# A change to a kernel

A Trainium2 kernel in Tile for eight cores. Each change is traced through the code before it is run; then its result is given, and at the end why.

## The inputs

From the reference program:

~~~python
kernel_name = 'mk_conv_preact_d2_conv_nhwc768_r2_94e408'
~~~

The reference program's inputs, by name, type and shape, before any split over the cores:

~~~text
x: bfloat16 [4, 32, 32, 384]
L0_conv_in_proj_w: bfloat16 [384, 384]
L0_conv_conv_w: bfloat16 [192, 1, 3, 3]
L0_conv_conv_b: bfloat16 [192]
L0_conv_x_proj_w: bfloat16 [4, 56, 192]
L0_conv_dt_projs_w: bfloat16 [4, 192, 24]
L0_conv_dt_projs_b: bfloat16 [4, 192]
L0_conv_A_logs: bfloat16 [768, 16]
L0_conv_Ds: bfloat16 [768]
L0_conv_out_norm_g: bfloat16 [192]
L0_conv_out_norm_b: bfloat16 [192]
L0_conv_out_proj_w: bfloat16 [384, 192]
L1_conv_w_qkv: bfloat16 [384, 1152]
L1_conv_b_qkv: bfloat16 [1152]
L1_conv_w_proj: bfloat16 [384, 384]
L1_conv_b_proj: bfloat16 [384]
L1_conv_rel_pos_h: bfloat16 [95, 32]
L1_conv_rel_pos_w: bfloat16 [95, 32]
~~~

## The kernel

This version passes the check below. Parts that the changes do not touch are left out, as marked.

~~~python
import ml_dtypes
import numpy as np
import concourse.bass as bass
import concourse.tile as tile
from concourse import mybir
from concourse.libnrt import PhysicalAddress, logical_to_physical_core_id
from concourse.replica_groups import get_dma_mask_from_physical
F32 = mybir.dt.float32
BF = mybir.dt.bfloat16
AF = mybir.ActivationFunctionType
ALU = mybir.AluOpType
AX = mybir.AxisListType
# ... lines 13 to 20 left out
def _np_consts():
# ... lines 22 to 48 left out
    c["ropeq"] = np.stack([co, si], 1).astype(bf)
    c["ropek"] = np.stack([co * sc, si * sc], 1).astype(bf)
# ... lines 51 to 59 left out
def kernel(tc, ins, outs):
    nc = tc.nc
    out = outs[0]
    V, S, G, T, Y = nc.vector, nc.scalar, nc.gpsimd, nc.tensor, nc.sync
# ... lines 64 to 66 left out
    other = (pid + 1) % 2
    from contextlib import ExitStack
    with ExitStack() as es:
        P = es.enter_context(tc.tile_pool(name="pers", bufs=1))
        W = es.enter_context(tc.tile_pool(name="work", bufs=2))
# ... lines 72 to 76 left out
        def big(name):
            return PS.tile([128, 1024], F32, name=name, tag="big", bufs=2)
        def small(name):
            return PS.tile([128, 512], F32, name=name, tag="small", bufs=3)
        def opst(name):
            return PS.tile([128, 512], F32, name=name, tag="ops", bufs=1)
        def mm(o, l, r, start=True, stop=True):
            return T.matmul(o, l, r, start=start, stop=stop)
        xtok = A.tile([128, 8, 384], BF, name="xtok")
        xv = ins["x"][0].rearrange("h w c -> (h w) c").rearrange("(i p) c -> p i c", p=128)
        for i in range(4):
            Y.dma_start(out=xtok[:, 2 * i:2 * i + 2, :], in_=xv[:, 2 * i:2 * i + 2, :])
        ident = P.tile([128, 128], BF, name="ident")
        S.dma_start(out=ident[:], in_=consts["ident"][:])
        grp = P.tile([128, 3, 32], F32, name="grp")
        S.dma_start(out=grp[:], in_=consts["grp"][:])
        grpt = P.tile([32, 384], F32, name="grpt")
        S.dma_start(out=grpt[:], in_=consts["grpt"][:])
# ... lines 95 to 105 left out
        def vec_load(q, nm):
            for s, hv in hs:
                Y.dma_start(out=vecs[:, q, s:s + 1], in_=ins[nm].rearrange("(d o) -> d o", o=1)[bass.ds(hv * 96, 96), :])
        for s, hv in hs:
            Y.dma_start(out=w1[:, s, :, :], in_=wi[bass.ds(hv, 1), :, :, :])
        for s, hv in hs:
            Y.dma_start(out=cw[:, s, :], in_=cwv[bass.ds(hv * 96, 96), :])
        dtw = A.tile([96, 4, 24], BF, name="dtw")
        Y.dma_start(out=dtw[:], in_=ins["L0_conv_dt_projs_w"].rearrange("k d r -> d k r"))
        for s, hv in hs:
            Y.dma_start(out=xpd[:, s, :, :], in_=ins["L0_conv_x_proj_w"].rearrange("k c d -> c k d")[0:24, :, bass.ds(hv * 96, 96)])
        for s, hv in hs:
            Y.dma_start(out=xpw[:, :, s, :], in_=xpv[:, :, bass.ds(hv * 96, 96)])
        vec_load(0, "L0_conv_conv_b")
        dtb = A.tile([96, 4], BF, name="dtb")
        Y.dma_start(out=dtb[:], in_=ins["L0_conv_dt_projs_b"].rearrange("k d -> d k"))
        alog = A.tile([12, 4, 128], BF, name="alog")
        av = ins["L0_conv_A_logs"].rearrange("r n -> (r n)").rearrange("(k h j p) -> h j k p", k=4, h=2, j=12)
        Y.dma_start(out=alog[:], in_=av[bass.ds(half, 1), :, :, :])
        dsk = A.tile([96, 4], BF, name="dsk")
        dsv = ins["L0_conv_Ds"].rearrange("(k d) -> d k", k=4)
        Y.dma_start(out=dsk[:], in_=dsv[bass.ds(half * 96, 96), :])
        for s, hv in hs:
            Y.dma_start(out=wo[:, :, s, :], in_=wov[:, :, bass.ds(hv * 96, 96)])
        sel = P.tile([128, 184], BF, name="sel")
# ... lines 131 to 137 stand in the diff
            m2 = W.tile([128, 3, 1], F32, name="m2")
            V.tensor_tensor(m2[:], mv[:, :, 0:1], mv[:, :, 0:1], ALU.mult)
            V.tensor_tensor(mv[:, :, 1:2], mv[:, :, 1:2], m2[:], ALU.add)
# ... lines 141 to 146 stand in the diff
            V.scalar_tensor_tensor(gs[:, 3:4], gs[:, 1:2], 1e-5, gs[:, 2:3], ALU.add, ALU.subtract)
            G.tensor_tensor(gs[:, 1:2], gs[:, 3:4], mhalf[0:32, 0:1], ALU.pow)
            V.scalar_tensor_tensor(gs[:, 2:3], gs[:, 0:1], -1.0, gs[:, 1:2], ALU.mult, ALU.mult)
# ... lines 150 to 155 stand in the diff
        xT = P.tile([128, 3, 1024], BF, name="xT")
        bs0 = W.tile([128, 3, 2, 6], F32, name="bs")
        for n in range(2):
            for c in range(3):
                pt = small("xps")
                for i in range(4):
                    mm(pt[:, i * 128:(i + 1) * 128], xtok[:, 4 * n + i, c * 128:(c + 1) * 128], ident[:])
                V.bn_stats(bs0[:, c, n, :], pt[:])
                S.copy(xT[:, c, n * 512:(n + 1) * 512], pt[:])
        H2 = (slice(0, 512), slice(512, 1024))
        xn = A.tile([128, 3, 1024], BF, name="xn")
        def warm(n, src):
            for _ in range(n):
                pt = small("warm")
                mm(pt[:], ident[:], src)
        rs0 = group_stats(bs0)
        w1T = A.tile([128, 3, 2, 2, 96], BF, name="w1T")
        for c in range(3):
            pt = small("w1t")
            for g in range(4):
                mm(pt[:, g * 96:(g + 1) * 96], w1[:, g // 2, g % 2, c * 128:(c + 1) * 128], ident[0:96, 0:96])
            S.copy(w1T[:, c, :, :, :], pt[:, 0:384].rearrange("p (a b c) -> p a b c", a=2, b=2))
        dg = A.tile([96, 2, 9, 96], BF, name="dg")
        for s in range(2):
            G.tensor_tensor(dg[:, s, :, :], ident[0:96, 0:96].unsqueeze(1).broadcast_to([96, 9, 96]),
                            cw[:, s, :].unsqueeze(2).broadcast_to([96, 9, 96]), ALU.mult)
        dtT = A.tile([24, 4, 96], BF, name="dtT")
        pt = small("dtt")
        for k in range(4):
            mm(pt[0:24, k * 96:(k + 1) * 96], dtw[:, k, :], ident[0:96, 0:96])
        S.copy(dtT[:], pt[0:24, 0:384].rearrange("p (k d) -> p k d", k=4))
        MT = A.tile([96, 2, 4, 96], BF, name="MT")
        for s in range(2):
            pt = small("mt")
            for k in range(4):
                mm(pt[0:96, k * 96:(k + 1) * 96], xpd[:, s, k, :], dtT[:, k, :])
            S.copy(MT[:, s, :, :], pt[0:96, 0:384].rearrange("p (k d) -> p k d", k=4))
        xpB = C.tile([96, 2, 4, 8, 16], BF, name="xpB")
        xpC = C.tile([96, 2, 4, 8, 16], BF, name="xpC")
        for s in range(2):
            pt = small("xpt")
            for q in range(2):
                mm(pt[0:96, q * 112:(q + 1) * 112], xpw[:, q, s, :], ident[0:112, 0:112])
            pv = pt[0:96, 0:224].rearrange("p (k c) -> p k c", k=4)
            S.copy(xpB[:, s, :, :, :], pv[:, :, 24:40].unsqueeze(2).broadcast_to([96, 4, 8, 16]))
            S.copy(xpC[:, s, :, :, :], pv[:, :, 40:56].unsqueeze(2).broadcast_to([96, 4, 8, 16]))
        Acol = C.tile([128, 48], F32, name="Acol")
        pt = small("alt")
        for k in range(4):
            mm(pt[:, 12 * k:12 * k + 12], alog[:, k, :], ident[0:12, 0:12])
        V.tensor_scalar(Acol[:], pt[:, 0:48], 80.0, None, ALU.min)
        dsum = A.tile([96, 1], F32, name="dsum")
        V.tensor_reduce(dsum[:], dsk[:], AX.X, ALU.add)
        dsd = C.tile([96, 96], BF, name="dsd")
        V.tensor_scalar(dsd[:], ident[0:96, 0:96], dsum[:, 0:1], None, ALU.mult)
        warm(8, xT[:, 2, H2[1]])
        for n in range(2):
            for i in range(3):
                V.tensor_scalar(xn[:, i, H2[n]], xT[:, i, H2[n]], rs0[:, i, 0:1], rs0[:, i, 1:2], ALU.mult, ALU.add)
        woT = P.tile([96, 2, 384], BF, name="woT")
        pad = A.tile([96, 2, 34, 34], BF, name="pad")
        G.memset(pad[:], 0.0)
        xc = C.tile([96, 2, 1024], BF, name="xc")
        xcc = C.tile([96, 2, 1024], BF, name="xcc")
        gsz = P.tile([96, 2, 1024], BF, name="gsz")
        bsz = P.tile([96, 2, 1024], BF, name="bsz")
# ... lines 222 to 224 left out
        def in_proj(s, g, n):
            pt = small(f"ip{g}")
            for c in range(3):
                mm(pt[0:96, :], w1T[:, c, s, g, :], xn[:, c, H2[n]], start=(c == 0), stop=(c == 2))
            return pt
        def bc_rep(k, which, p, eng):
            src = xc if k % 2 == 0 else xcc
            wt, store = ((xpB, Br), (xpC, Cr))[which]
            if p == 0 and k % 2 == 0:
                store[k // 2] = C.tile([128, 2, 2, 512], BF, name="BC"[which] + "r", bufs=2)
            pt = opst(f"bc{k}")
            for s in range(2):
                mm(pt[:], wt[:, s, k, :, :].rearrange("p a b -> p (a b)"), src[:, s, p::2], start=(s == 0), stop=(s == 1))
            if eng is S:
                S.copy(store[k // 2][:, k % 2, p, :], pt[:])
            else:
                V.tensor_copy(store[k // 2][:, k % 2, p, :], pt[:])
        with tc.manual_schedule(engines={mybir.EngineType.Activation}):
            for s in range(2):
                for n in range(2):
# ... lines 245 to 249 left out
                    else:
                        S.copy(dst, sv)
            for s in range(2):
                for n in range(2):
                    pt = small(f"cv{s}")
# ... lines 255 to 257 left out
                    S.activation(xc[:, s, H2[n]], pt[0:96, :], AF.Silu, bias=vecs[:, 0, s:s + 1])
                V.tensor_copy(xcc[:, s, :].rearrange("p (w h) -> p w h", w=32), xc[:, s, :].rearrange("p (h w) -> p w h", w=32))
            for k in range(4):
                src = xc if k % 2 == 0 else xcc
                pt = big(f"dt{k}")
                for p in range(2):
                    for s in range(2):
                        mm(pt[0:96, H2[p]], MT[:, s, k, :], src[:, s, p::2], start=(s == 0), stop=(s == 1))
                S.activation(delta[:, k, :], pt[0:96, :], AF.Softplus, bias=dtb[:, k:k + 1])
                (V if k < 2 else G).tensor_tensor(du[:, k, :].rearrange("p (t m) -> p t m", t=2), delta[:, k, :].rearrange("p (t m) -> p t m", t=2),
                                                   src[:, 0, :].rearrange("p (m t) -> p t m", t=2), ALU.mult)
                if k == 1:
                    for w in range(2):
                        for kk in range(2):
                            for p in range(2):
                                bc_rep(kk, w, p, V)
            S.activation(Acol[:], Acol[:], AF.Exp)
            V.tensor_scalar(Acol[:], Acol[:], -1.0, None, ALU.mult)
        for s in range(2):
            for n in range(2):
                pt = in_proj(s, 1, n)
                V.tensor_copy(gsz[:, s, H2[n]], pt[0:96, :])
        wq = P.tile([128, 3, 1152], BF, name="wq")
        bq = P.tile([128, 2, 6], BF, name="bq")
        wp = P.tile([128, 3, 384], BF, name="wp")
        ropeq = P.tile([128, 2, 512], BF, name="ropeq")
        ropek = P.tile([128, 2, 1024], BF, name="ropek")
        kext = P.tile([128, 12, 1024], BF, name="kext")
        relp = P.tile([64, 2, 4, 32], BF, name="relp")
        bvc = P.tile([128, 3], BF, name="bvc")
        bpr = P.tile([1, 384], BF, name="bpr")
        qext = P.tile([128, 12, 512], BF, name="qext")
        wqs = P.tile([128, 3, 768], BF, name="wqs")
        cen = P.tile([96, 2, 96], BF, name="cen")
        def const_loads():
            D = Y.dma_start
            bqv = ins["L1_conv_b_qkv"]
            vec_load(1, "L0_conv_out_norm_g")
            vec_load(2, "L0_conv_out_norm_b")
            yield
            D(out=cen[:], in_=consts["cen"][:])
            D(out=wp[:], in_=ins["L1_conv_w_proj"].rearrange("(i p) m -> p i m", p=128))
            yield
            for i in range(3):
                D(out=wq[:, i, :], in_=ins["L1_conv_w_qkv"][i * 128:(i + 1) * 128, :])
                yield
            D(out=bq[:, 0, :], in_=bqv[0:768].rearrange("(i p) -> p i", p=128))
            for two in range(2):
                D(out=bq[two:128:2, 1, :], in_=bqv[0:768].rearrange("(i p t) -> t p i", p=64, t=2)[1 - two])
            yield
            D(out=bvc[:], in_=bqv[768:1152].rearrange("(i p) -> p i", p=128))
            D(out=bpr[:], in_=ins["L1_conv_b_proj"].rearrange("(o c) -> o c", o=1))
            yield
            for r in range(4):
                D(out=relp[0:47, 0, r, :], in_=ins["L1_conv_rel_pos_h"][bass.ds(half * 16, 47), :])
                D(out=relp[0:63, 1, r, :], in_=ins["L1_conv_rel_pos_w"][0:63, :])
                if r % 2:
                    yield
            D(out=ropeq[:], in_=consts["ropeq"][:, :, bass.ds(half * 512, 512)])
            yield
            for a in range(2):
                D(out=ropek[:, a, :], in_=consts["ropek"][:, a, :])
                yield
            for hd in range(12):
                D(out=kext[:, hd, :], in_=consts["kstat"][hd % 4])
                yield
                if hd % 2:
                    D(out=qext[:, hd - 1, :], in_=consts["zero"][:])
                    D(out=qext[:, hd, :], in_=consts["zero"][:])
                    yield
        one1 = P.tile([1, 128], BF, name="one1")
        G.memset(one1[:], 1.0)
        onec = P.tile([96, 1], BF, name="onec")
        G.memset(onec[:], 1.0)
        bpv = P.tile([1, 384], BF, name="bpv")
        rt = P.tile([128, 128], BF, name="rt")
        def side_work():
            for s in range(2):
                pt = opst("wot")
                for i in range(3):
# ... lines 338 to 369 stand in the diff
        hb = [C.tile([128, 2, 514], BF, name=f"hb{i}") for i in range(3)]
        for t_ in hb:
            G.memset(t_[:, :, 0:1], 0.0)
            G.memset(t_[:, :, 513:514], 0.0)
        one16 = C.tile([16, 96], BF, name="one16")
        G.memset(one16[:], 1.0)
        yps = big("yps")
        for p in range(2):
            mm(yps[0:96, H2[p]], dsd[:], xc[:, 0, p::2], start=True, stop=False)
        nil = C.tile([16, 512], BF, name="nil")
        G.memset(nil[:], 0.0)
        def y_acc(k, p, lhs, rhs, stop=False):
            if k % 2 == 0:
                mm(yps[0:96, H2[p]], lhs, rhs, start=False, stop=stop)
                return
            rv = rhs.rearrange("p (a b h) -> p b h a", a=16, b=2)
            yv = yps[0:96, :].rearrange("p (b h q a) -> p b q h a", b=2, h=16, q=2)
            for b in range(2):
                mm(yv[:, b, p, :, :], lhs, rv[:, b, :, :], start=False, stop=stop)
# ... lines 389 to 395 stand in the diff
        def where(b):
            dr, j = b // 12, b % 12
            F, L = (0, 1) if dr == 0 else (1, 0)
            return dr, j, F, L
        def load(b):
            dr, j, F, L = where(b)
            dtr = WA.tile([128, 2, 1024], BF, name="dtr", bufs=2)
            dur = WA.tile([128, 2, 1024], BF, name="dur", bufs=2)
            r = slice(8 * j, 8 * j + 8)
            for t_, src in ((dtr, delta), (dur, du)):
                Y.dma_start(out=t_[:], in_=src[r, 2 * dr:2 * dr + 2, :].unsqueeze(1).broadcast_to([8, 16, 2, 1024]))
            st[b] = dict(dtr=dtr, dur=dur)
        def decay(b):
            dr, j, F, L = where(b)
            d = st[b]
            ds = big("dsum")
            for t in range(2):
                for p in range(2):
                    mm(ds[:, H2[t]], spread[:, 128 * j:128 * j + 128], delta[:, 2 * dr + t, H2[p]], start=(p == 0), stop=(p == 1))
            a = WA.tile([128, 2, 2, 512], BF, name="a", bufs=3)
            ap = WA.tile([128, 2, 512], F32, name="ap", bufs=3)
            for t in range(2):
                c = 12 * (2 * dr + t) + j
                S.activation(a[:, t, :, :].rearrange("p a b -> p (a b)"), d["dtr"][:, t, :], AF.Exp, scale=Acol[:, c:c + 1])
            for t in range(2):
                c = 12 * (2 * dr + t) + j
                S.activation(ap[:, t, :], ds[:, H2[t]], AF.Exp, scale=Acol[:, c:c + 1])
            d.update(a=a, ap=ap)
        def inject(b):
# ... lines 425 to 428 left out
            for t in range(2):
                (V if b == 0 else G).tensor_tensor(db[:, t, :, :], dv[:, t, :, :], Br[dr][:, t, :, :], ALU.mult)
            d.update(db=db)
        def fold(b):
# ... lines 433 to 435 left out
            V.tensor_tensor(t1[:], d["a"][:, :, L, :], d["db"][:, :, F, :], ALU.mult)
            bps = []
            for t in range(2):
                bp = small("bp")
                mm(bp[:], ident[:], t1[:, t, :], start=True, stop=False)
                mm(bp[:], ident[:], d["db"][:, t, L, :], start=False, stop=True)
                bps.append(bp)
            d["bp"] = bps
        def cross(b):
# ... lines 445 to 447 left out
            V.tensor_tensor(cfa[:], d["a"][:, :, F, :], Cr[dr][:, :, F, :], ALU.mult)
            d["cfa"] = cfa
        def scan(b):
# ... lines 451 to 453 left out
            for t in range(2):
                o, x0, x1_ = h[:, t, 1:513], d["ap"][:, t, :], d["bp"][t][:]
                if dr == 0:
                    V.tensor_tensor_scan(o, x0, x1_, 0.0, ALU.mult, ALU.add)
                else:
                    V.tensor_tensor_scan(o[:, ::-1], x0[:, ::-1], x1_[:, ::-1], 0.0, ALU.mult, ALU.add)
        def emit_y(b):
# ... lines 461 to 463 left out
            pv_ = slice(0, 512) if dr == 0 else slice(2, 514)
            g1 = WA.tile([128, 2, 512], BF, name="g1", bufs=2)
            g2 = WA.tile([128, 2, 512], BF, name="g2", bufs=2)
            V.tensor_tensor(g1[:], h[:, :, 1:513], Cr[dr][:, :, L, :], ALU.mult)
            V.tensor_tensor(g2[:], d["cfa"][:], h[:, :, pv_], ALU.mult)
# ... lines 469 to 474 left out
        def direct_a(k):
            F = k // 2
            cb = WA.tile([16, 512], BF, name="cb", bufs=1)
            V.tensor_tensor(cb[:], Br[k // 2][0:16, k % 2, F, :], Cr[k // 2][0:16, k % 2, F, :], ALU.mult)
            dct[k] = opst("cb_ps")
            mm(dct[k][0:96, :], one16[:], cb[:])
        def direct_b(k):
            F = k // 2
            tm = WA.tile([96, 512], BF, name="tm", bufs=1)
            V.tensor_tensor(tm[:], dct[k][0:96, :], du[:, k, H2[F]], ALU.mult)
            y_acc(k, F, ident[0:96, 0:96], tm[:])
        with tc.manual_schedule(engines={E.Activation, E.DVE, E.PE, E.SP, E.Pool}):
# ... lines 487 to 495 left out
            for b in range(NB):
                if b >= 1:
                    for _ in range(2):
                        next(loads, None)
                if b + 3 < NB:
                    load(b + 3)
                if b + 2 < NB:
                    inject(b + 2)
                if b == 1:
                    for s in range(2):
                        G.tensor_scalar(gcol[:, s:s + 1], vecs[:, 1, s:s + 1], 1.0 / 192, None, ALU.mult)
                        G.tensor_copy(gcol[:, 2 + s:3 + s], vecs[:, 2, s:s + 1])
                scan(b)
                if b + 1 < NB:
                    fold(b + 1)
                    cross(b + 1)
# ... lines 512 to 528 stand in the diff
                pass
            for _ in loads:
                pass
        esW.close()
        esC.close()
        B = es.enter_context(tc.tile_pool(name="pb", bufs=1, reuse_waits="tile"))
# ... lines 535 to 544 stand in the diff
                d = logical_to_physical_core_id(l ^ 1, arm.node_id_4, trn_type="TRN2")
                pa = PhysicalAddress.from_phys(d)
                mask = get_dma_mask_from_physical(arm.pa.phys, d)
                cc.remote_dma(yo[:], yy[:], remote_sem=cc.sems[0], pid=pa.pnc, routing_id=pa.rid, dma_engine_mask=mask)
                cc.wait_inc(cc.sems[0], bin(mask).count("1"), acquire=[yo[:]])
        man = tc.manual_schedule(engines={E.Activation, E.DVE, E.PE, E.Pool})
        man.__enter__()
        bdh = B.tile([128, 16, 4, 32], BF, name="bdh")
        bdw = B.tile([128, 32, 4, 32], BF, name="bdw")
        V.memset(bdh[:], 0.0)
        V.memset(bdw[:], 0.0)
        for hh in range(4):
            r = slice(32 * hh, 32 * hh + 32)
            for dst, n, o, blk in ((bdh, 16, 31, (hh + 1) % 4), (bdw, 32, 64 + 31, (hh + 2) % 4)):
                b = rt[r, o:o + 1]
                V.tensor_copy(dst[r, :, blk, :], bass.AP(b.tensor, b.offset, [b.ap[0], [1, n], [-1, 32]]))
        x1 = B.tile([128, 3, 1024], BF, name="x1")
        x1q = B.tile([128, 3, 512], BF, name="x1q")
        bs1 = W.tile([128, 3, 2, 6], F32, name="bs")
# ... lines 564 to 590 stand in the diff
            for s in range(2):
                V.tensor_tensor(yc[:, s, H2[n]], ycp[n][0:96, H2[s]], gsz[:, s, H2[n]], ALU.mult)
            if n == 0:
                x1_base(0, 0)
            for i in range(4):
                for s in range(2):
                    c0 = n * 512 + i * 128
                    mm(vp[:, 4 * n + i:4 * n + i + 1], sq[:, s, c0:c0 + 128], onec[:], start=(s == 0), stop=(s == 1))
            rstd = W.tile([128, 4], F32, name="rstd")
            V.tensor_scalar(rstd[:], vp[:, 4 * n:4 * n + 4], 1.0 / 192, 1e-5, ALU.mult, ALU.add)
            rb = W.tile([128, 4], BF, name="rstb")
            G.tensor_tensor(rb[:], rstd[:], mhalf[:, 0:4], ALU.pow)
            rstb.append(rb)
            if n == 0:
                x1_base(0, 1)
        x1_base(0, 2)
        rp = big("rp")
# ... lines 608 to 622 stand in the diff
            V.tensor_scalar(x2q[:, i, :], x1[:, i, bass.ds(half * 512, 512)], rs1[:, i, 0:1], rs1[:, i, 1:2], ALU.mult, ALU.add)
        for i in range(3):
            V.tensor_scalar(x2[:, i, H2[0]], x1[:, i, H2[0]], rs1[:, i, 0:1], rs1[:, i, 1:2], ALU.mult, ALU.add)
# ... lines 626 to 703 stand in the diff
            mx = WB.tile([128, 1], BF, name="mx", bufs=6)
            V.tensor_reduce(mx[:], pt[:], AX.X, ALU.max, negate=True)
# ... lines 706 to 752 stand in the diff
                    r = l % 8
                    phys = [logical_to_physical_core_id(l - r + i, arm.node_id_4, trn_type="TRN2") for i in range(8)]
                    if r:
                        pa = PhysicalAddress.from_phys(phys[0])
                        mask = get_dma_mask_from_physical(arm.pa.phys, phys[0])
                        cc.remote_dma(every[c][:, r, :, :], fin[c][:], remote_sem=cc.sems[0], pid=pa.pnc, routing_id=pa.rid, dma_engine_mask=mask)
                    else:
# ... lines 760 to 794 stand in the diff
~~~

## The check

Each version is built for the chip and then run in the instruction-level simulator with its race detector on. The run must end, and the outputs must be finite and agree with the reference within bounds. A version can fail by a data race, a semaphore race, a deadlock, NaN or inf, wrong values, a read of memory that it has not written, or a refusal by the build. The simulator fills memory that was never written with NaN and refuses most reads of bytes that still belong to an earlier tile. Tile gives a tile its slot at its first write; tiles of one tag take their slots in the order in which the code first writes them, while other ready work may be reordered; a deadlock over slots is found when the kernel is built.

## Change 1, to the kernel above

~~~diff
--- before.py
+++ after.py
@@ -131,7 +131,7 @@
         S.dma_start(out=sel[:], in_=consts["sel"][:])
         mhalf = P.tile([128, 8], F32, name="mhalf")
         G.memset(mhalf[:], -0.5)
-        def group_stats(bs):
+        def group_stats(bs, fill=None):
             mv = W.tile([128, 3, 2], F32, name="mv")
             for i in range(3):
                 V.bn_aggr(mv[:, i, :], bs[:, i, :, :])
@@ -141,6 +141,8 @@
             gp = opst("gp")
             for i in range(3):
                 mm(gp[0:32, 0:2], grp[:, i, :], mv[:, i, :], start=(i == 0), stop=(i == 2))
+            if fill is not None:
+                warm(3, fill)
             gs = W.tile([32, 4], F32, name="gs")
             V.tensor_copy(gs[:, 0:2], gp[0:32, 0:2])
             V.tensor_tensor(gs[:, 2:3], gs[:, 0:1], gs[:, 0:1], ALU.mult)
@@ -150,6 +152,8 @@
             gb = opst("gb")
             for i in range(3):
                 mm(gb[:, 2 * i:2 * i + 2], grpt[:, i * 128:(i + 1) * 128], gs[:, 1:3])
+            if fill is not None:
+                warm(2, fill)
             rs = W.tile([128, 3, 2], F32, name="rs")
             V.tensor_copy(rs[:], gb[:, 0:6].rearrange("p (a b) -> p a b", a=3))
             return rs
@@ -338,32 +342,31 @@
                     mm(pt[0:96, i * 128:(i + 1) * 128], wo[:, i, s, :], ident[:])
                 S.copy(woT[:, s, :], pt[0:96, 0:384])
                 yield
-            for s in range(2):
-                S.activation(gsz[:, s, :], gsz[:, s, :], AF.Silu)
-            yield
-            for s in range(2):
-                S.activation(bsz[:, s, :], gsz[:, s, :], AF.Identity, scale=gcol[:, 2 + s:3 + s])
-                yield
-                S.activation(gsz[:, s, :], gsz[:, s, :], AF.Identity, scale=gcol[:, s:s + 1])
-                yield
+            pt = opst("relt")
+            mm(pt[:, 0:47], relp[0:47, 0, :, :].rearrange("p a b -> p (a b)"), ident[0:47, 0:47])
+            mm(pt[:, 64:127], relp[0:63, 1, :, :].rearrange("p a b -> p (a b)"), ident[0:63, 0:63])
+            S.copy(rt[:, 0:47], pt[:, 0:47])
+            S.copy(rt[:, 64:127], pt[:, 64:127])
+            yield
+            pt = opst("bpv_ps")
+            for i in range(3):
+                mm(pt[0:1, 0:384], bvc[:, i:i + 1], wp[:, i, :], start=(i == 0), stop=False)
+            mm(pt[0:1, 0:384], one1[:, 0:1], bpr[:], start=False, stop=True)
+            S.copy(bpv[:], pt[0:1, 0:384])
+            yield
+        def wqs_work():
             for i in range(3):
                 wv = wq[:, i, 0:768].rearrange("p (m t) -> p m t", t=2)
                 ws = wqs[:, i, :].rearrange("p (m t) -> p m t", t=2)
                 S.copy(ws[:, :, 0:1], wv[:, :, 1:2])
                 S.copy(ws[:, :, 1:2], wv[:, :, 0:1])
                 yield
-            pt = opst("relt")
-            mm(pt[:, 0:47], relp[0:47, 0, :, :].rearrange("p a b -> p (a b)"), ident[0:47, 0:47])
-            mm(pt[:, 64:127], relp[0:63, 1, :, :].rearrange("p a b -> p (a b)"), ident[0:63, 0:63])
-            S.copy(rt[:, 0:47], pt[:, 0:47])
-            S.copy(rt[:, 64:127], pt[:, 64:127])
-            yield
-            pt = opst("bpv_ps")
-            for i in range(3):
-                mm(pt[0:1, 0:384], bvc[:, i:i + 1], wp[:, i, :], start=(i == 0), stop=False)
-            mm(pt[0:1, 0:384], one1[:, 0:1], bpr[:], start=False, stop=True)
-            S.copy(bpv[:], pt[0:1, 0:384])
-            yield
+        def gate_work():
+            for s in range(2):
+                S.activation(gsz[:, s, :], gsz[:, s, :], AF.Silu)
+            for s in range(2):
+                S.activation(bsz[:, s, :], gsz[:, s, :], AF.Identity, scale=gcol[:, 2 + s:3 + s])
+                S.activation(gsz[:, s, :], gsz[:, s, :], AF.Identity, scale=gcol[:, s:s + 1])
         gcol = C.tile([96, 4], F32, name="gcol")
         spread = C.tile([96, 1536], BF, name="spread")
         Y.dma_start(out=spread[:], in_=consts["spread"][:])
@@ -389,7 +392,7 @@
         esA.close()
         esW = ExitStack()
         WA = esW.enter_context(tc.tile_pool(name="wa", bufs=2, reuse_waits="tile"))
-        side, loads = side_work(), const_loads()
+        side, wside, loads = side_work(), wqs_work(), const_loads()
         E = mybir.EngineType
         NB = 24
         st = {}
@@ -512,17 +515,17 @@
                 if b + 2 < NB:
                     decay(b + 2)
                 emit_y(b)
-                m, dk = b % 12, 2 * (b // 12)
-                if m in (2, 4):
-                    direct_a(dk + m // 4)
-                elif m in (3, 5):
-                    direct_b(dk + m // 5)
-                elif b in (1, 6, 7, 8):
-                    i = max(0, b - 5)
-                    for p in range(2):
-                        bc_rep(2 + i // 2, i % 2, p, S)
-                if b >= 2 and m not in (2, 3, 4, 5):
+                if b < 8:
+                    bc_rep(2 + b // 2 % 2, b // 4, b % 2, S)
+                elif b < 12 or 14 <= b < 18:
+                    i = b - 8 if b < 12 else b - 10
+                    (direct_b if i % 2 else direct_a)(i // 2)
+                else:
                     next(side, None)
+                if b in (14, 15, 16):
+                    next(wside)
+                if b == NB - 2:
+                    gate_work()
             for p in range(2):
                 mm(yps[0:96, H2[p]], one16[:], nil[:], start=False, stop=True)
             for _ in side:
@@ -535,10 +538,10 @@
         WB = es.enter_context(tc.tile_pool(name="wb", bufs=2, reuse_waits="tile"))
         vext = B.tile([128, 8, 12, 33], BF, name="vext")
         G.memset(vext[:, :, :, 32:33], 1.0)
-        yy = B.tile([96, 1024], BF, name="yy")
-        yo = B.tile([96, 1024], BF, name="yo")
-        S.copy(yy[:, 0::2], yps[0:96, 0:512])
-        V.tensor_copy(yy[:, 1::2], yps[0:96, 512:1024])
+        yy = B.tile([96, 2, 512], BF, name="yy")
+        yo = B.tile([96, 2, 512], BF, name="yo")
+        S.copy(yy[:, 0, :], yps[0:96, 0:512])
+        V.tensor_copy(yy[:, 1, :], yps[0:96, 512:1024])
         with tc.collective(replica_groups=GROUPS, shared_outs=[yo[:]], sems=1) as cc:
             for arm in tc.SwitchCoreId([mybir.EngineType.Pool], n=128):
                 l = arm.logical
@@ -564,27 +567,29 @@
         yg = B.tile([96, 2, 1024], BF, name="yg")
         yc = B.tile([96, 2, 1024], BF, name="yc")
         sq = B.tile([96, 2, 1024], BF, name="sq")
+        def tok(t_, n):
+            return t_[:, :, n * 256:(n + 1) * 256].rearrange("c p m -> c m p")
         ycp = [big(f"yc{n}") for n in range(2)]
         for n in range(2):
             for s in range(2):
-                mm(ycp[n][0:96, H2[s]], cen[:, s, :], yy[:, H2[n]], start=True, stop=False)
+                mm(ycp[n][0:96, H2[s]], cen[:, s, :], tok(yy, n), start=True, stop=False)
         warm(6, xT[:, 2, H2[1]])
         for n in range(2):
             for s in range(2):
-                mm(ycp[n][0:96, H2[s]], cen[:, 1 - s, :], yo[:, H2[n]], start=False, stop=True)
+                mm(ycp[n][0:96, H2[s]], cen[:, 1 - s, :], tok(yo, n), start=False, stop=True)
         vp = opst("vp")
         rp = None
         rstb = []
         xps_ = {}
         def x1_base(n, i):
-            xps_[n, i] = small("x1p")
-            mm(xps_[n, i][:], ident[:], xT[:, i, H2[n]], start=True, stop=False)
-            for s in range(2):
-                mm(xps_[n, i][:], woT[:, s, i * 128:(i + 1) * 128], bsz[:, s, H2[n]], start=False, stop=False)
+            xps_[n, i] = (x1b[:, H2[i]] if i < 2 else opst("x1o")[:]) if n else small("x1p")[:]
+            mm(xps_[n, i], ident[:], xT[:, i, H2[n]], start=True, stop=False)
+            for s in range(2):
+                mm(xps_[n, i], woT[:, s, i * 128:(i + 1) * 128], bsz[:, s, H2[n]], start=False, stop=False)
         def x1_gate(n, i):
             for s in range(2):
-                mm(xps_[n, i][:], woT[:, s, i * 128:(i + 1) * 128], yg[:, s, H2[n]], start=False, stop=(s == 1))
-            S.copy(x1[:, i, H2[n]], xps_[n, i][:])
+                mm(xps_[n, i], woT[:, s, i * 128:(i + 1) * 128], yg[:, s, H2[n]], start=False, stop=(s == 1))
+            S.copy(x1[:, i, H2[n]], xps_[n, i])
         for n in range(2):
             for s in range(2):
                 S.activation(sq[:, s, H2[n]], ycp[n][0:96, H2[s]], AF.Square, scale=1.0 / 192)
@@ -608,15 +613,18 @@
         for n in range(2):
             for i in range(4):
                 mm(rp[0:96, n * 512 + i * 128:n * 512 + (i + 1) * 128], rstb[n][:, i:i + 1].broadcast_to([128, 96]), ident[:])
+            if n == 0:
+                x1b = big("x1b")
+                for i in range(3):
+                    x1_base(1, i)
             for s in range(2):
                 V.tensor_tensor(yg[:, s, H2[n]], yc[:, s, H2[n]], rp[0:96, H2[n]], ALU.mult)
         for n in range(2):
             for i in range(3):
-                if n:
-                    x1_base(n, i)
                 x1_gate(n, i)
-                V.bn_stats(bs1[:, i, n, :], xps_[n, i][:])
-        rs1 = group_stats(bs1)
+                V.bn_stats(bs1[:, i, n, :], xps_[n, i])
+        warm(4, xT[:, 2, H2[1]])
+        rs1 = group_stats(bs1, xT[:, 2, H2[1]])
         x2 = B.tile([128, 3, 1024], BF, name="x2")
         x2q = B.tile([128, 3, 512], BF, name="x2q")
         for i in range(3):
@@ -626,78 +634,97 @@
             S.activation(x2[:, i, H2[1]], x1[:, i, H2[1]], AF.Identity, scale=rs1[:, i, 0:1], bias=rs1[:, i, 1:2])
         G.tensor_copy(x1q[:], x1[:, :, bass.ds(half * 512, 512)])
         def qkv_group(g):
-            prod = []
-            for a, wt in ((0, wq), (1, wqs)):
-                pt = small("qps")
+            def proj(a, w, x):
+                pt = small("qk")
                 for i in range(3):
-                    mm(pt[:], wt[:, i, g * 128:(g + 1) * 128], x2q[:, i, :], start=(i == 0), stop=(i == 2))
-                m_ = WB.tile([128, 512], BF, name=f"qm{a}")
-                V.scalar_tensor_tensor(m_[:], pt[:], bq[:, a, g:g + 1], ropeq[:, a, :], ALU.add, ALU.mult)
-                prod.append(m_)
-                yield
+                    mm(pt[:], w[:, i, :], x[:, i, :], start=(i == 0), stop=(i == 2))
+                return pt
+            wa = (wq, wqs)
+            qm = []
+            for a in range(2):
+                pt = proj(a, wa[a][:, :, g * 128:(g + 1) * 128], x2q)
+                qm.append(WB.tile([128, 512], BF, name=f"qm{a}"))
+                V.scalar_tensor_tensor(qm[a][:], pt[:], bq[:, a, g:g + 1], ropeq[:, a, :], ALU.add, ALU.mult)
+                if a == 0:
+                    yield
             qst = WB.tile([128, 3, 512], BF, name="qst")
-            qr = qst[:, 0, :]
-            V.tensor_tensor(qr, prod[0][:], prod[1][:], ALU.add)
-            if g == 0:
-                for hh in range(4):
-                    r = slice(32 * hh, 32 * hh + 32)
-                    G.tensor_copy(qext[r, hh, :], qst[r, 0, :])
-            prod = []
-            for a, wt in ((0, wq), (1, wqs)):
-                m_ = WB.tile([128, 1024], BF, name=f"km{a}")
-                for n in range(2):
-                    pt = small("kps")
-                    for i in range(3):
-                        mm(pt[:], wt[:, i, 384 + g * 128:384 + (g + 1) * 128], x2[:, i, H2[n]], start=(i == 0), stop=(i == 2))
-                    V.scalar_tensor_tensor(m_[:, H2[n]], pt[:], bq[:, a, 3 + g:4 + g], ropek[:, a, H2[n]], ALU.add, ALU.mult)
-                    yield
-                prod.append(m_)
+            V.tensor_tensor(qst[:, 0, :], qm[0][:], qm[1][:], ALU.add)
             for hh in range(4):
                 r = slice(32 * hh, 32 * hh + 32)
-                eng = V if g == 0 or (g == 1 and hh < 2) else G
-                eng.tensor_tensor(kext[r, 4 * g + hh, :], prod[0][r, :], prod[1][r, :], ALU.add)
+                if g == 0:
+                    G.tensor_copy(qext[r, hh, :], qst[r, 0, :])
+                else:
+                    G.dma_start(out=qext[r, 4 * g + hh, :], in_=qst[r, 0, :])
+            yield
+            km = [WB.tile([128, 1024], BF, name=f"km{a}") for a in range(2)]
+            def kpart(a, n):
+                pt = proj(a, wa[a][:, :, 384 + g * 128:384 + (g + 1) * 128], x2[:, :, H2[n]])
+                V.scalar_tensor_tensor(km[a][:, H2[n]], pt[:], bq[:, a, 3 + g:4 + g], ropek[:, a, H2[n]], ALU.add, ALU.mult)
+            def rel_send(part, hs_):
+                for hh in hs_:
+                    r = slice(32 * hh, 32 * hh + 32)
+                    Y.dma_start(out=qext[r, 4 * g + (hh - part) % 4, :], in_=qst[r, part, :])
+            kpart(0, 0)
+            yield
+            kpart(1, 0)
             rh = small("rh")
             for h in range(16):
                 mm(rh[:, h * 32:(h + 1) * 32], bdh[:, h, :, :].rearrange("p a b -> p (a b)"), qst[:, 0, h * 32:(h + 1) * 32])
-            if g == 0:
-                for hh in range(4):
-                    r = slice(32 * ((hh + 1) % 4), 32 * ((hh + 1) % 4) + 32)
-                    S.copy(qext[r, hh, :], rh[r, :])
-            else:
+            if g:
                 S.copy(qst[:, 1, :], rh[:])
             yield
+            kpart(0, 1)
+            if g:
+                rel_send(1, (0, 1))
             rw = small("rw")
             qv = qst[:, 0, :].rearrange("p (h w) -> p w h", w=32)
             for w in range(32):
                 mm(rw[:, w * 16:(w + 1) * 16], bdw[:, w, :, :].rearrange("p a b -> p (a b)"), qv[:, w, :])
             rv = rw[:].rearrange("p (w h) -> p w h", h=16)
-            if g == 0:
+            if g:
+                S.copy(qst[:, 2, :].rearrange("p (h w) -> p w h", w=32), rv)
+            else:
                 for hh in range(4):
+                    r = slice(32 * ((hh + 1) % 4), 32 * ((hh + 1) % 4) + 32)
+                    S.copy(qext[r, hh, :], rh[r, :])
                     r = slice(32 * ((hh + 2) % 4), 32 * ((hh + 2) % 4) + 32)
                     S.copy(qext[r, hh, :].rearrange("p (h w) -> p w h", w=32), rv[r])
-            else:
-                S.copy(qst[:, 2, :].rearrange("p (h w) -> p w h", w=32), rv)
-                for hh in range(4):
-                    r = slice(32 * hh, 32 * hh + 32)
-                    for part in range(3):
-                        (Y if part else G).dma_start(out=qext[r, 4 * g + (hh - part) % 4, :], in_=qst[r, part, :])
-            yield
+            yield
+            kpart(1, 1)
+            for hh in range(4):
+                r = slice(32 * hh, 32 * hh + 32)
+                eng = V if hh == 0 or (g == 0 and hh == 1) else G
+                eng.tensor_tensor(kext[r, 4 * g + hh, :], km[0][r, :], km[1][r, :], ALU.add)
+            if g == 0:
+                return
+            rel_send(1, (2, 3))
+            yield
+            rel_send(2, (0, 1))
+            yield
+            rel_send(2, (2, 3))
+            yield
+        def v_work():
+            for tk in range(8):
+                pt = small("vps")
+                for i in range(3):
+                    mm(pt[:, 0:384], x2[:, i, tk * 128:(tk + 1) * 128], wq[:, i, 768:1152], start=(i == 0), stop=(i == 2))
+                S.copy(vext[:, tk, :, 0:32], pt[:, 0:384].rearrange("p (h d) -> p h d", h=12))
+                yield
         for _ in qkv_group(0):
             pass
-        for tk in range(8):
-            pt = small("vps")
-            for i in range(3):
-                mm(pt[:, 0:384], x2[:, i, tk * 128:(tk + 1) * 128], wq[:, i, 768:1152], start=(i == 0), stop=(i == 2))
-            S.copy(vext[:, tk, :, 0:32], pt[:, 0:384].rearrange("p (h d) -> p h d", h=12))
-        CH = [(0, 1), (2, 3)]
-        steps = [(c, hd) for c in range(len(CH)) for hd in range(12)]
-        every = [B.tile([128, 8, 2, 384], BF, name=f"every{c}") for c in range(len(CH))]
-        osu = [B.tile([128, 2, 12, 33], F32, name=f"osu{c}") for c in range(len(CH))]
-        fin = [B.tile([128, 2, 384], BF, name=f"fin{c}") for c in range(len(CH))]
-        mxs, prs = {}, {}
+        CH = [(0, 2), (2, 1), (3, 1)]
+        steps = []
+        for g, c in ((0, 0), (0, 2), (1, 0), (2, 0), (1, 2)):
+            steps += [[(4 * g + h, c), (4 * g + h, c + 1)] for h in range(4)]
+        steps += [[(hd, q), (hd + 1, q)] for q in (2, 3) for hd in (8, 10)]
+        NS = len(steps)
+        every = [B.tile([128, 8, n, 384], BF, name=f"every{c}") for c, (_, n) in enumerate(CH)]
+        fin = [B.tile([128, n, 384], BF, name=f"fin{c}") for c, (_, n) in enumerate(CH)]
+        osu = B.tile([128, 4, 12, 33], F32, name="osu")
+        oTs = B.tile([128, 3, 4, 128], BF, name="oTs")
+        prs = {}
         def row_max(s, i):
-            c, hd = steps[s]
-            qt = CH[c][i]
+            hd, qt = steps[s][i]
             pt = big("sqk")
             for u in range(2):
                 mm(pt[:, u * 512:(u + 1) * 512], qext[:, hd, qt * 128:(qt + 1) * 128], kext[:, hd, u * 512:(u + 1) * 512])
@@ -706,47 +733,55 @@
             mr = 32 * ((hd + 3) % 4)
             Y.dma_start(out=qext[mr:mr + 1, hd, qt * 128:(qt + 1) * 128], in_=mx[:])
         def expo(s, j):
-            c, hd = steps[s]
-            q0 = CH[c][0] * 128
+            (h0, q0), (h1, q1) = steps[s]
             if j == 0:
                 prs[s] = WB.tile([128, 8, 256], BF, name="pr", bufs=3)
             pt = small("sps")
             for u in range(2):
-                kt = 2 * j + u
-                mm(pt[:, u * 256:(u + 1) * 256], kext[:, hd, kt * 128:(kt + 1) * 128], qext[:, hd, q0:q0 + 256])
+                kt = slice((2 * j + u) * 128, (2 * j + u + 1) * 128)
+                if h0 == h1:
+                    mm(pt[:, u * 256:(u + 1) * 256], kext[:, h0, kt], qext[:, h0, q0 * 128:q0 * 128 + 256])
+                else:
+                    for v, (hd, qt) in enumerate(steps[s]):
+                        mm(pt[:, u * 256 + v * 128:u * 256 + v * 128 + 128], kext[:, hd, kt], qext[:, hd, qt * 128:qt * 128 + 128])
             S.activation(prs[s][:, 2 * j:2 * j + 2, :], pt[:].rearrange("p (a b) -> p a b", a=2), AF.Exp)
         ops_t = {}
         def pv(s, i):
-            c, hd = steps[s]
+            (h0, q0), (h1, q1) = steps[s]
             if i == 0:
                 ops_t[s] = opst("ops")
+            hd = steps[s][i][0]
             for kt in range(8):
                 mm(ops_t[s][:, i * 33:(i + 1) * 33], prs[s][:, kt, i * 128:(i + 1) * 128], vext[:, kt, hd, :], start=(kt == 0), stop=(kt == 7))
             if i == 1:
-                S.copy(osu[c][:, :, hd, :], ops_t[s][:, 0:66].rearrange("p (a b) -> p a b", a=2))
+                S.copy(osu[:, q0:q1 + 1, h0:h1 + 1, :].rearrange("p q h d -> p (q h) d") if h0 != h1 else osu[:, q0:q1 + 1, h0, :],
+                       ops_t[s][:, 0:66].rearrange("p (a b) -> p a b", a=2))
         ov = out.rearrange("b h w c -> (b h w) c").rearrange("(r a p) c -> p r a c", r=8, p=128)
-        def finish(c):
-            rc = WB.tile([128, 24, 1], F32, name="rc")
-            ou = osu[c][:].rearrange("p a h d -> p (a h) d")
-            V.reciprocal(rc[:], ou[:, :, 32:33])
-            osb = WB.tile([128, 2, 384], BF, name="osb")
-            for a in range(2):
-                V.tensor_tensor(osb[:, a, :].rearrange("p (h d) -> p h d", h=12), osu[c][:, a, :, 0:32], rc[:, 12 * a:12 * a + 12, :].broadcast_to([128, 12, 32]), ALU.mult)
-            yield
-            for a, qt in enumerate(CH[c]):
-                pt = small("oT")
-                for i in range(3):
-                    mm(pt[:, i * 128:(i + 1) * 128], osb[:, a, i * 128:(i + 1) * 128], ident[:])
-                oT = WB.tile([128, 384], BF, name="oTs")
-                V.tensor_copy(oT[:], pt[:, 0:384])
-                fp = small("fp")
-                mm(fp[:, 0:384], one1[:], bpv[:], start=True, stop=False)
-                for i in range(3):
-                    mm(fp[:, i * 128:(i + 1) * 128], x1q[:, i, qt * 128:(qt + 1) * 128], ident[:], start=False, stop=False)
-                for i in range(3):
-                    mm(fp[:, 0:384], oT[:, i * 128:(i + 1) * 128], wp[:, i, :], start=False, stop=(i == 2))
-                S.copy(fin[c][:, a, :], fp[:, 0:384])
-                yield
+        def norm(q0, n, g):
+            hs_ = slice(4 * g, 4 * g + 4)
+            rc = WB.tile([128, n, 4, 1], F32, name="rc")
+            V.reciprocal(rc[:], osu[:, q0:q0 + n, hs_, 32:33])
+            osb = WB.tile([128, n, 128], BF, name="osb")
+            V.tensor_tensor(osb[:].rearrange("p a (h d) -> p a h d", h=4), osu[:, q0:q0 + n, hs_, 0:32], rc[:].broadcast_to([128, n, 4, 32]), ALU.mult)
+            yield
+            pt = small("oT")
+            for a in range(n):
+                mm(pt[:, a * 128:(a + 1) * 128], osb[:, a, :], ident[:])
+            V.tensor_copy(oTs[:, g, q0:q0 + n, :].rearrange("p a b -> p (a b)"), pt[:, 0:n * 128])
+            yield
+        fps = {}
+        def proj_base(qt):
+            fps[qt] = small("fp")
+            mm(fps[qt][:, 0:384], one1[:], bpv[:], start=True, stop=False)
+            for i in range(3):
+                mm(fps[qt][:, i * 128:(i + 1) * 128], x1q[:, i, qt * 128:(qt + 1) * 128], ident[:], start=False, stop=False)
+            for g in range(2):
+                mm(fps[qt][:, 0:384], oTs[:, g, qt, :], wp[:, g, :], start=False, stop=False)
+        def proj_end(c, a):
+            qt = CH[c][0] + a
+            mm(fps[qt][:, 0:384], oTs[:, 2, qt, :], wp[:, 2, :], start=False, stop=True)
+            S.copy(fin[c][:, a, :], fps[qt][:, 0:384])
+        def send(c):
             with tc.collective(replica_groups=GROUPS, shared_outs=[every[c][:]], sems=1, stream=f"gather{c}") as cc:
                 for arm in tc.SwitchCoreId([mybir.EngineType.Pool], n=128):
                     l = arm.logical
@@ -760,35 +795,55 @@
                         cc.wait_entry_barrier(synchronizes=[every[c][:]])
                         n = sum(bin(get_dma_mask_from_physical(phys[i], phys[0])).count("1") for i in range(1, 8))
                         cc.wait_inc(cc.sems[0], n, acquire=[every[c][:]])
-            a0, a1 = CH[c][0], CH[c][-1] + 1
-            qs = (G, G) if c == 0 else (Y, S)
-            qs[0].dma_start(out=ov[:, 0, a0:a1, :], in_=fin[c][:])
-            for r in range(1, 8):
-                qs[r % 2].dma_start(out=ov[:, r, a0:a1, :], in_=every[c][:, r, :, :])
-            yield
-        NS = len(steps)
-        side = [qkv_group(1)]
-        for s in range(-2, NS + 1):
+        def write(c):
+            a0, n = CH[c]
+            last = c == len(CH) - 1
+            Y.dma_start(out=ov[:, 0, a0:a0 + n, :], in_=fin[c][:])
+            for a in range(n):
+                for i, (r0, r1) in enumerate(((1, 5), (5, 8))):
+                    (S if last and i else Y).dma_start(out=ov[:, r0:r1, a0 + a, :], in_=every[c][:, r0:r1, a, :])
+        def finish(c):
+            q0, n = CH[c]
+            yield from norm(q0, n, 2)
+            for a in range(n):
+                proj_base(q0 + a)
+                proj_end(c, a)
+                yield
+            send(c)
+            yield
+            write(c)
+        def chain(*gens):
+            for g_ in gens:
+                yield from g_
+        sched = {0: lambda: qkv_group(1), 4: lambda: qkv_group(2), 8: lambda: chain(norm(0, 2, 0), norm(2, 2, 0)),
+                 13: lambda: norm(0, 2, 1), 17: lambda: finish(0), 21: lambda: norm(2, 2, 1), 23: lambda: finish(1)}
+        side = v_work()
+        for s in range(-2, NS):
+            if s in sched:
+                for _ in side:
+                    pass
+                side = sched[s]()
+            if s in (8, 9, 10):
+                G.memset(every[s - 8][:, 1:8, :, :], 0.0)
             for i in range(2):
                 if s + 2 < NS:
                     row_max(s + 2, i)
-                if 0 <= s < NS:
+                if 0 <= s:
                     expo(s, 2 * i)
                     expo(s, 2 * i + 1)
                 if s >= 1:
                     pv(s - 1, i)
-                for it in side:
-                    next(it, None)
-                    if s < 0:
-                        next(it, None)
-            if s in (1, 5):
-                for _ in side[0]:
-                    pass
-                side = [qkv_group(2)] if s == 1 else []
-            if s in (2, 11):
-                G.memset(every[s // 10][:, 1:8, :, :], 0.0)
-            if s == 12:
-                side = [finish(0)]
+                next(side, None)
+                if s < 0:
+                    next(side, None)
+        for _ in side:
+            pass
+        proj_base(3)
+        for i in range(2):
+            pv(NS - 1, i)
+        for _ in norm(3, 1, 2):
+            pass
+        proj_end(2, 0)
         man.__exit__(None, None, None)
-        for _ in finish(1):
-            pass
+        send(2)
+        write(2)
~~~

### Trace

1. The hunks in order.
 - `group_stats` gains `fill`, adding `warm(3)` and `warm(2)` (PSUM tag "small").
 - `side_work` loses its `gsz`/`bsz` and `wqs` parts to `gate_work` and `wqs_work`.
 - The 24-trip loop gets a new dispatch of `bc_rep`, `direct_a`, `direct_b` (tag "ops"), `side`, `wside` and the gate.
 - `yy`/`yo` become [96,2,512], read through `tok`.
 - `x1_base(1,i)` moves earlier, into `x1b` (tag "big") and `x1o` (tag "ops").
 - `qkv_group` is reordered and `v_work` becomes a generator.
 - `steps` become pairs of (head, q tile). `osu` is merged and `oTs` becomes persistent.
 - Finishing is split into `norm`, `proj_base`, `proj_end`, `send` and `write`, with three chunks and a `sched`.

2. `warm` is defined after `group_stats`. The first call, `group_stats(bs0)`, passes no fill, and the second comes long after `def warm`. The warm tiles take "small" slots. The three `x1p` tiles in that tag are read by `S.copy` and `bn_stats` written before `warm(4, ...)`. `gb` waits for `gp`, whose only reader is the earlier V copy. Closed.

3. Loop dispatch, `bc_rep(2 + b // 2 % 2, b // 4, b % 2, S)`:
 - b=0 gives (2,0,0), b=1 (2,0,1), b=2 (3,0,0), b=3 (3,0,1), b=4 (2,1,0), b=7 (3,1,1).
 - The tiles are created at p=0 with k=2, so at b=0 for `Br[1]` and b=4 for `Cr[1]`.
 - First use of `Br[1]` is `inject(12)` at b=10, and of `Cr[1]` `cross(12)` at b=11. Both are filled by b=7.

 Trips 8 to 11 give i=0..3: a(0), b(0), a(1), b(1). Trips 14 to 17 give i=4..7: a(2), b(2), a(3), b(3). "ops" has one slot and `dct[k]` holds it from one trip to the next. Does another `opst` fall between? `side` runs only in the else branch (b=12, 13, 18 to 23), and `wqs_work` uses no PSUM. Closed.

4. `side_work` has four yields, consumed at b=12, 13, 18 and 19. `loads` advances twice per trip from b=1. `wq` comes at yields 3 to 5 and `relp` at 8 and 9, so both are written by about b=5. `next(wside)` has no default, but there are three yields and three calls, after `wq` is in. `gate_work` runs at b=22. `gcol` is written at b=1, and `gsz` before the loop. Its order per s is `bsz` from `gsz`, then `gsz` in place, as before. `gcol` is in pool C, which closes after the loop. Closed.

5. `yy[:, p, m]` holds token 2m+p. `tok(t_, n)` takes m in 256n..256n+255 in (m p) order, giving tokens 512n..512n+511 in order, so values match the old `yy[:, H2[n]]`. Both cores use the same layout, so the exchange agrees. The moving operand is [96,256,2] against a 2D output of 512 columns. Element counts agree and the pattern has two free dims. Whether the builder demands equal ranks is not shown by a printed line; the Trainium skill does not say. This stays a small residue.

6. Does `x1_base` deadlock over slots? `yc0` and `yc1` hold both "big" slots, and `rp` takes one after its readers. `x1b` takes the other; the readers of `yc1` (Square and the `yc` multiply) precede `rp` in the code. `x1o` takes the "ops" slot from `vp`, whose last reader is the `rstd` of n=1, also earlier. `x1_base(0,i)` holds the three "small" slots until `x1_gate(0,i)`, and no "small" is asked for in between.

 PE order is rp n=0, bases for n=1, rp n=1, then gates. rp n=1 needs only `rstb[1]`, computed earlier. Accumulation: `x1b` halves are separate 2 KiB banks, and `x1o` is a third. The PSUM page of the Trainium skill says that a first matmul clears written bits over its whole bank in the quadrants it writes, so groups open at once in the same quadrants, each with its own `start=True`, need separate banks. Here they have them. Closed.

7. `qkv_group(0)`: `rh` is held until after `rw`. The live "small" tiles are `rh`, the `kpart(0,1)` tile and `rw`, which is three of three slots. `kpart(1,1)` comes after the `S.copy` lines that read `rh` and `rw`. For g>0, `rh` and `rw` are copied at once. `rel_send(1, ...)` follows the write of `qst[:, 1, :]`, and `rel_send(2, ...)` that of `qst[:, 2, :]`. Rows and heads match the old `(hh - part) % 4`. `Pool` reads only SBUF (`qst`, `km`). Closed.

8. `steps` by index: 0–3 heads 0–3 with q0,1; 4–7 heads 0–3 with q2,3; 8–11 heads 4–7 with q0,1; 12–15 heads 8–11 with q0,1; 16–19 heads 4–7 with q2,3; 20,21 q2 for heads 8–11; 22,23 q3. All 48 pairs occur once.

 `v_work`: s=-2,-1 give 2×2×2 = 8 advances for eight tiles, before `pv(0)` at s=1. Group 1 starts at s=0 and is drained at s=4; its first `row_max(8)` is at s=6. Group 2 is drained at s=8, before `row_max(12)` at s=10. Closed.

9. `norm` against `osu`:
 - At s=8 the first advance is `norm(0,2,0)`, steps 0–3. `norm(2,2,0)` starts at s=9, and `pv(7,1)` was written at s=8.
 - s=13 needs `pv(11)`, written at s=12; s=17 needs `pv(15)` at s=16; s=21 needs `pv(19)` at s=20.
 - `finish(1)` at s=23 needs `pv(21)` at s=22.
 - The final `norm(3,1,2)` follows `pv(23,1)`.

 `proj_base(0)` at s=18 reads `oTs` of groups 0 and 1, written by s=14. `proj_base(3)` follows `norm(2,2,1)`. Nothing is read early.

10. `expo` puts head v at column u·256+v·128, and `pv` reads `i*128`, which agrees. The `pv` output for two heads is `"p q h d -> p (q h) d"` with q of size 1, so the merge needs no stride match. The two-q form is `osu[:, q0:q1 + 1, h0, :]`. In `norm`, the V operands have three free dims (n, 4, 32). The Trainium skill's page on DVE scalar operands gives `s3s3d3_tt` three 3-D patterns, and its SBUF page puts the partition count in a separate field, so this fits.

11. Space: `osu` is 4·12·33·4 = 6336 bytes, as before in two tiles. `oTs` adds 3072 bytes, while the old WB `oTs` (2·768) and the larger `osb` go. There is no growth.

12. `send` and `write`: `every[c]` is zeroed at s=8, 9, 10 and sent from s=19 on. `write(0)` now sits on SP, ahead of later `mx` transfers. Can that form a cycle? The gather needs other cores' `fin[0]`, which are written at s=18, before `write(0)` and the `mx` transfers that follow it, and Pool needs no later `mx`. No cycle. `fin[c]` of one tile matches `every[c][:, r, :, :]` at [128,1,384]. In `write`, `ov[:, r0:r1, a0 + a, :]` and `every[c][:, r0:r1, a, :]` are both [128, r1-r0, 384], covering r=1..7. The use of three gather streams depends on the builder; no printed line sets a limit.

13. Weighing: no fault was found. The riskiest new access is `x1b`/`x1o` on the slots of `yc1` and `vp`, closed by the `yc` and `rstd` lines of n=1 preceding `rp = big("rp")`. What remains is operand-rank acceptance in `tok` and the number of streams. The forecast is a pass.

Verdict before the run: it passes the check (chance of passing: 79 in 100).

### Result

The version passed the check.

## Why change 1 passed

A near version read memory that it had not written, or went out of bounds:

~~~text
concourse.bass_interp.WorkerFailure: Worker process crashed during simulation: 1 (exit code 1), 2 (exit code 1), 3 (exit code 1), 4 (exit code 1), 5 (exit code 1), 6 (exit code 1), 7 (exit code 1), 8 (exit code 1)
Worker 1 raised RuntimeError: Attempt to read data for sbuf tensor osu_2200 (id: 329) accessed memory that's potentially conflicting with
- a_1535 (line 418, id: 280)
(The other workers' errors are in this exception's `raised`, and on stderr.)
~~~

From that version to this one:

~~~diff
--- before.py
+++ after.py
@@ -817,5 +817,5 @@
                 yield from g_
         sched = {0: lambda: qkv_group(1), 4: lambda: qkv_group(2), 8: lambda: chain(norm(0, 2, 0), norm(2, 2, 0)),
-                 13: lambda: norm(0, 2, 1), 16: lambda: finish(0), 20: lambda: norm(2, 2, 1), 22: lambda: finish(1)}
+                 13: lambda: norm(0, 2, 1), 17: lambda: finish(0), 21: lambda: norm(2, 2, 1), 23: lambda: finish(1)}
         side = v_work()
         for s in range(-2, NS):
@@ -837,9 +837,9 @@
                 if s < 0:
                     next(side, None)
+        for _ in side:
+            pass
         proj_base(3)
         for i in range(2):
             pv(NS - 1, i)
-        for _ in side:
-            pass
         for _ in norm(3, 1, 2):
             pass
~~~

It holds because every `norm` starts only after the last `pv` whose `osu` columns it reads. The decisive line is `13: lambda: norm(0, 2, 1), 17: lambda: finish(0), 21: lambda: norm(2, 2, 1), 23: lambda: finish(1)`.

In trip s the loop writes `pv(s - 1, i)` and then `next(side, None)`. A generator set at s therefore runs its first part at i=0, before `pv(s - 1, 1)`. Only that second call does the `S.copy` into `osu`.

The near version had 16, 20 and 22. At s=16, `finish(0)` enters `norm(0, 2, 2)`, whose `V.reciprocal` reads heads 8 to 11 of q tiles 0 and 1. Step 15 is head 11, and its copy is written only at s=16, i=1. Those bytes of `osu` had not been written and still belonged to an earlier tile, which fits the message naming `osu` and `a`. It names no instruction; likely it is this `V.reciprocal`.

Keys 20 and 22 had the same gap against steps 19 and 21. One trip later, `pv(15)`, `pv(19)` and `pv(21)` are complete. The rule, that a read must follow its write in the written code, comes from the code and from the check's refusal in the message.

The trace in hindsight. The forecast was right. Step 9 decided it: it matches each `norm` start to its last `pv`, the margin that the near version lost. 

Step 13 ranks `x1b`/`x1o` as the riskiest access, while the near run shows the tightest place was the `sched` keys of step 9.

Step 12 rests partly on an assumption: `write(0)` "ahead of later `mx` transfers" is written order only, since SP is not among the engines of `man`.

The pass settles for the checker the doubts over the `tok` operand's shape in step 5 and the three gather streams in step 12. It settles neither for a chip (not run).

To carry over. When work is moved into a generator advanced inside a pipelined loop, compare its first advance, down to the inner index, with the trip and inner index at which the last copy it reads is written.
